# A change to a kernel

A Trainium2 kernel in raw Bass. Each change is traced through the code before it is run; then its result is given, and at the end why.

## The inputs

The reference program's inputs, by name, type and shape:

~~~text
dense_ctx: float32 [1024, 16]
ids: int32 [1024, 32]
tbl_0: float32 [12500, 32]
tbl_1: float32 [125000, 32]
tbl_2: float32 [125000, 32]
tbl_3: float32 [12500, 32]
tbl_4: float32 [1250, 32]
tbl_5: float32 [125000, 32]
tbl_6: float32 [1250, 32]
tbl_7: float32 [1000, 32]
tbl_8: float32 [1000, 32]
tbl_9: float32 [12500, 32]
tbl_10: float32 [1000, 32]
tbl_11: float32 [1000, 32]
tbl_12: float32 [12500, 32]
tbl_13: float32 [1250, 32]
tbl_14: float32 [1000, 32]
tbl_15: float32 [1250, 32]
tbl_16: float32 [1000, 32]
tbl_17: float32 [125000, 32]
tbl_18: float32 [1250, 32]
tbl_19: float32 [1250, 32]
tbl_20: float32 [125000, 32]
tbl_21: float32 [1000, 32]
tbl_22: float32 [125000, 32]
tbl_23: float32 [1250, 32]
tbl_24: float32 [1000, 32]
tbl_25: float32 [12500, 32]
tbl_26: float32 [1000, 32]
tbl_27: float32 [1250, 32]
tbl_28: float32 [1250, 32]
tbl_29: float32 [1250, 32]
tbl_30: float32 [1250, 32]
tbl_31: float32 [125000, 32]
W_top1: float32 [272, 512]
b_top1: float32 [512]
W_top2: float32 [512, 256]
b_top2: float32 [256]
W_top3: float32 [256, 1]
L0_rec_W0: float32 [1024, 128]
L0_rec_W1: float32 [4096, 128]
~~~

## The kernel

This version passes the check below. Parts that the changes do not touch are left out, as marked.

~~~python
import concourse.bass as bass
from concourse import mybir
from contextlib import ExitStack
import itertools
F32 = mybir.dt.float32
I32 = mybir.dt.int32
ALU = mybir.AluOpType
ACT = mybir.ActivationFunctionType
P = 128
N_FIELDS = 32
DIM = 32
NQ = 4
HALF = 16
SUB = 8
PAIRS = 28
THIRD = 32
MORE = 16
RTC = 2 * P + MORE
RAB = HALF * HALF
ONES = 16
SLOTS = 59
Y1T = 7
# ... lines 23 to 41 stand in the diff
    B = out.shape[0]
    ND, H1, H2 = dense_t.shape[0], w_top1.shape[2], w_top2.shape[2]
    TILES = B // P
    UNITS = 4
    UG = 8
    GROUPS = 8
    TRIOS = 3
    SLOTS_TILE = UNITS * TRIOS
# ... lines 50 to 55 stand in the diff
    KT = 56
    ctx = ExitStack()
    with ctx:
        def sb(name, shape, dt=F32):
            return ctx.enter_context(nc.sbuf_tensor(name, shape, dt))
        def ps(name, shape):
            return ctx.enter_context(nc.psum_tensor(name, shape, F32))
        def sem(name):
            return ctx.enter_context(nc.semaphore(name))
        def view(t, at, dims):
            return bass.AP(t.tensor, t.offset + at, [list(t.ap[0])] + [list(d) for d in dims])
        ident = sb("ident", [P, P])
        idc = sb("idc", [P, TILES, P // NQ], I32)
        base = sb("base", [P, 1], I32)
        rows = sb("rows", [P, TILES, P // NQ], I32)
        sym = sb("sym", [P, RTC + RAB])
        y1w = sb("y1w", [P, Y1T, P])
        wt1 = sb("wt1", [P, 2, H1])
        wt1d = sb("wt1d", [P, H1])
        wt2 = sb("wt2", [P, N1, H2])
        dT = sb("dT", [P, B])
        vec = sb("vec", [P, N1 + 2 * N2])
# ... lines 78 to 90 stand in the diff
        h2 = sb("h2", [P, N2, P])
        y = [sb(f"y{i}", [1, P]) for i in range(2)]
        w1s = TS[1][:, 0:F, :]
# ... lines 94 to 101 stand in the diff
        M = ps("M", [P, N1, P])
        const_s = sem("const_s")
        table_loaded = sem("table_loaded")
        ids_loaded = sem("ids_loaded")
        w0_loaded = sem("w0_loaded")
        y1_loaded = sem("y1_loaded")
        w1_loaded = [sem(f"w1_loaded{i}") for i in range(W1P)]
        tower_loaded = sem("tower_loaded")
        rows_made = sem("rows_made")
        zeroed = sem("zeroed")
        ones_set = sem("ones_set")
        tower_zero = sem("tower_zero")
        sym_made = sem("sym_made")
        y1w_made = sem("y1w_made")
        wt3_made = sem("wt3_made")
        gathered = [[sem(f"gathered{i}{j}") for j in range(UNITS)] for i in range(2)]
        rt_made = sem("rt_made")
# ... lines 119 to 137 stand in the diff
        y1_kept = sem("y1_kept")
        l1_made = sem("l1_made")
        l1_kept = sem("l1_kept")
        l1_also = sem("l1_also")
        l2_made = sem("l2_made")
        l2_kept = sem("l2_kept")
        l2_also = sem("l2_also")
        y_made = sem("y_made")
        y_kept = sem("y_kept")
        y_stored = [sem(f"y_stored{i}") for i in range(2)]
        def wait(eng, s, value):
# ... lines 149 to 171 stand in the diff
            if k > 0 and j < KT // Y2_PER:
                return k - 1, range(Y2_PER * j, Y2_PER * j + Y2_PER)
            return None
        def tile_at(t, step):
            k, j = divmod(t, SLOTS_TILE)
# ... lines 177 to 182 stand in the diff
            eng.dma_start(idc[:, :, :], ids).then_inc(ids_loaded, 16)
            eng.dma_start(base[:, :], bases).then_inc(ids_loaded, 16)
            eng.dma_start(sym[:, :], w0_cols[0]).then_inc(w0_loaded, 16)
            eng.dma_start(raw, w0_cols[1]).then_inc(w0_loaded, 16)
            per = F // W1P
            for i in range(W1P):
                eng.dma_start(w1s[:, per * i:per * i + per, :], w1[:, per * i:per * i + per, :]).then_inc(w1_loaded[i], 16)
            eng.dma_start(y1w[:, :, :], w0_rows[0]).then_inc(y1_loaded, 16)
            eng.dma_start(raw_y1, w0_rows[1]).then_inc(y1_loaded, 16)
            eng.dma_start(wt1[:, :, :], w_top1).then_inc(tower_loaded, 16)
            eng.dma_start(wt2[:, :, :], w_top2).then_inc(tower_loaded, 16)
            eng.dma_start(vec[:, :], vec_in).then_inc(tower_loaded, 16)
            eng.wait_ge(tower_zero, 3)
            eng.dma_start(wt1d[0:ND, :], w_dense).then_inc(tower_loaded, 16)
            eng.dma_start(dT[0:ND, :], dense_t).then_inc(tower_loaded, 16)
            for k in range(TILES):
                eng.wait_ge(y_kept, k + 1)
                eng.dma_start(out[P * k:P * k + P, :].rearrange("b o -> o b"), y[k % 2][:, :]).then_inc(y_stored[k % 2], 16)
            for par in range(2):
                eng.wait_ge(y_stored[par], 16 * (TILES // 2))
        @block.gpsimd
        def _(eng):
            eng.memset(ident[:, :], 0.0).then_inc(const_s, 1)
            eng.wait_ge(const_s, 1)
            eng.affine_select(out=ident[:, :], in_=ident[:, :], compare_op=ALU.not_equal, fill=1.0,
                              base=0, pattern=[[-1, P]], channel_multiplier=1).then_inc(const_s, 1)
            eng.wait_ge(rows_made, 1)
            for k in range(TILES):
                par = k % 2
                for unit in range(UNITS):
                    wait(eng, et_made, UNITS * (k - 2) + unit + 1)
                    for g in range(UG * unit, UG * unit + UG):
                        eng.indirect_dma_start(emb[par][:, g, :], None, table,
                                               bass.IndirectOffsetOnAxis(rows[:, k, g:g + 1], 0))\
                           .then_inc(gathered[par][unit], 16)
        @block.scalar
        def _(eng):
            def copy(dst, src):
# ... lines 221 to 256 stand in the diff
                copy(C[:, 4 * q:4 * q + 4, :].rearrange("p a l -> p (a l)"), bank).then_inc(c_kept, 1)
            def y2_copy(k):
                eng.wait_ge(y2_made, k + 1)
                wait(eng, l1_made, k)
                copy(zf[:, 1, :], WA[:, 0:P]).then_inc(y2_kept, 1)
            def y1_copy(k):
                eng.wait_ge(y1_made, k + 1)
                wait(eng, l1_made, k)
                copy(zf[:, 0, :], M[:, 0, :]).then_inc(y1_kept, 1)
            def hidden1(k):
                eng.wait_ge(l1_made, k + 1)
                wait(eng, l2_made, k)
                for a in range(N1):
                    eng.activation(h1[:, a, :], M[:, a, :], ACT.Relu, bias=vec[:, a:a + 1]).then_inc(l1_kept, 1)
            def hidden2(k):
                eng.wait_ge(l2_made, k + 1)
                wait(eng, y_made, k)
                for a in range(N2):
                    eng.activation(h2[:, a, :], M[:, a, :], ACT.Relu, bias=vec[:, N1 + a:N1 + a + 1]).then_inc(l2_kept, 1)
            def y_copy(k):
                eng.wait_ge(y_made, k + 1)
                wait(eng, y_stored[k % 2], 16 * (k // 2))
                copy(y[k % 2][:, :], M[0:1, 0, :]).then_inc(y_kept, 1)
            eng.wait_ge(const_s, 2)
# ... lines 281 to 301 stand in the diff
                pieces = y2_range(t)
                if pieces is not None and pieces[1][-1] == KT - 1:
                    y2_copy(pieces[0])
                if tile_at(t, Y1_AT) is not None:
                    y1_copy(tile_at(t, Y1_AT))
                if tile_at(t, L1_AT) is not None:
                    hidden1(tile_at(t, L1_AT))
                if tile_at(t, L2_AT) is not None:
# ... lines 310 to 315 stand in the diff
                eng.wait_ge(l1_made, END + c + 1)
                eng.activation(h1[:, c, :], L1_BANKS[c], ACT.Relu, bias=vec[:, c:c + 1]).then_inc(l1_kept, 1)
            eng.wait_ge(l2_made, END + 1)
            eng.activation(h2[:, 0, :], L2_BANKS[0], ACT.Relu, bias=vec[:, N1:N1 + 1]).then_inc(l2_kept, 1)
            y_copy(END)
        @block.vector
        def _(eng):
            def add(dst, a, b, s):
                eng.tensor_tensor(dst, a, b, ALU.add).then_inc(s, 1)
            def rt(h, col, dims):
# ... lines 326 to 429 stand in the diff
                                      ALU.mult).then_inc(z_made, 1)
                    eng.tensor_copy(view(rest, MORE, [[THIRD, GROUPS], [1, HALF]]), field(0, [[F, GROUPS], [1, HALF]]))\
                       .then_inc(z_made, 1)
            def rest_copies(u, part):
                k, unit = divmod(u, UNITS)
                ts = TS[k % 2]
                eng.wait_ge(t3_made, u + 1)
# ... lines 437 to 450 stand in the diff
            every = view(base[:, :], 0, [[0, TILES * P // NQ]])
            eng.tensor_tensor(rows[:, :, :].rearrange("p k g -> p (k g)"), idc[:, :, :].rearrange("p k g -> p (k g)"),
                              every, ALU.add).then_inc(rows_made, 1)
            for part in (wt1d[:, :], dT[:, :], wt3[:, :, :]):
                eng.memset(part, 0.0).then_inc(tower_zero, 1)
            for part in (eblk[0][:, :, :, :], eblk[1][:, :, :, :], TS[0][:, REST1, :], TS[1][:, REST1, :], TH[:, :, MORE:]):
                eng.memset(part, 0.0).then_inc(zeroed, 1)
            eng.wait_ge(w0_loaded, 16 * 2)
            eng.tensor_tensor(sym[:, :], sym[:, :], raw, ALU.add).then_inc(sym_made, 1)
# ... lines 460 to 478 stand in the diff
            eng.wait_ge(l2_made, END)
            for c in range(1, N1, 2):
                eng.wait_ge(l1_made, END + c + 1)
                eng.tensor_scalar(h1[:, c, :], L1_BANKS[c], vec[:, c:c + 1], 0.0, ALU.add, ALU.max).then_inc(l1_also, 1)
            eng.wait_ge(y_made, END)
            eng.wait_ge(l2_made, END + 2)
            eng.tensor_scalar(h2[:, 1, :], L2_BANKS[1], vec[:, N1 + 1:N1 + 2], 0.0, ALU.add, ALU.max).then_inc(l2_also, 1)
        @block.tensor
        def _(eng):
            def w0_w1(h):
# ... lines 489 to 514 stand in the diff
                k, unit = divmod(u, UNITS)
                eng.wait_ge(gathered[k % 2][unit], 16 * UG * (k // 2 + 1))
                wait(eng, z_made, NZ * u)
                for q in range(2):
                    g = UG * unit + NQ * q
                    t = eng.transpose(ET[:, P * q:P * q + P], emb[k % 2][:, g:g + NQ, :].rearrange("p g d -> p (g d)"), ident[:, :])
                t.then_inc(et_made, 1)
            def triples(t):
                u, r = divmod(t, TRIOS)
                if r == 0:
                    eng.wait_ge(z_made, NZ * (u + 1))
# ... lines 526 to 554 stand in the diff
                    m.then_inc(y2_made, 1)
# ... lines 556 to 564 stand in the diff
                m.then_inc(y1_made, 1)
            def hidden1(k):
                eng.wait_ge(y1_kept, k + 1)
                eng.wait_ge(y2_kept, k + 1)
                eng.wait_ge(tower_loaded, 16 * 5)
                for a in range(N1):
                    cols = slice(P * a, P * a + P)
                    for c in range(2):
                        eng.matmul(M[:, a, :], wt1[:, c, cols], zf[:, c, :], start=(c == 0), stop=False)
                    m = eng.matmul(M[:, a, :], wt1d[:, cols], dT[:, P * k:P * k + P], start=False, stop=True)
                m.then_inc(l1_made, 1)
            def hidden2(k):
                eng.wait_ge(l1_kept, N1 * (k + 1))
                for a in range(N2):
                    cols = slice(P * a, P * a + P)
                    for c in range(N1):
                        m = eng.matmul(M[:, a, :], wt2[:, c, cols], h1[:, c, :], start=(c == 0), stop=(c == N1 - 1))
                m.then_inc(l2_made, 1)
            def result(k):
                eng.wait_ge(l2_kept, N2 * (k + 1))
                eng.wait_ge(wt3_made, 1)
                for a in range(N2):
                    m = eng.matmul(M[:, 0, :], wt3[:, a, :], h2[:, a, :], start=(a == 0), stop=(a == N2 - 1))
                m.then_inc(y_made, 1)
            def last_tile():
                second(END, range(KT - 14))
                first(END)
                second(END, range(KT - 14, KT))
                eng.wait_ge(y1_kept, TILES)
                for a in range(N1):
                    eng.matmul(L1_BANKS[a], wt1[:, 0, P * a:P * a + P], zf[:, 0, :], start=True, stop=False)
                for a in range(N1):
                    eng.matmul(L1_BANKS[a], wt1d[:, P * a:P * a + P], dT[:, P * END:P * END + P], start=False, stop=False)
                eng.wait_ge(y2_kept, TILES)
                for a in range(N1):
                    eng.matmul(L1_BANKS[a], wt1[:, 1, P * a:P * a + P], zf[:, 1, :], start=False, stop=True).then_inc(l1_made, 1)
                for c in range(N1):
                    if c % 2 == 0:
                        eng.wait_ge(l1_kept, N1 * END + c // 2 + 1)
                    else:
                        eng.wait_ge(l1_also, c // 2 + 1)
                    for a in range(N2):
                        m = eng.matmul(L2_BANKS[a], wt2[:, c, P * a:P * a + P], h1[:, c, :], start=(c == 0), stop=(c == N1 - 1))
                        if c == N1 - 1:
                            m.then_inc(l2_made, 1)
                eng.wait_ge(l2_kept, N2 * END + 1)
                eng.matmul(M[:, 0, :], wt3[:, 0, :], h2[:, 0, :], start=True, stop=False)
                eng.wait_ge(l2_also, 1)
                eng.matmul(M[:, 0, :], wt3[:, 1, :], h2[:, 1, :], start=False, stop=True).then_inc(y_made, 1)
            eng.wait_ge(const_s, 2)
# ... lines 615 to 628 stand in the diff
                        weights(2 * (t - C_AT) + q)
                if y2_range(t) is not None:
                    second(*y2_range(t))
                if tile_at(t, Y1_AT) is not None:
                    first(tile_at(t, Y1_AT))
                if tile_at(t, L1_AT) is not None:
                    hidden1(tile_at(t, L1_AT))
                if tile_at(t, L2_AT) is not None:
                    hidden2(tile_at(t, L2_AT))
                if tile_at(t, Y_AT) is not None:
                    result(tile_at(t, Y_AT))
            last_tile()
def kernel(**inputs):
    import numpy as np
    import concourse.bacc as bacc
    from concourse.bass_utils import run_bass_kernel_spmd
    F = N_FIELDS
    ids = np.asarray(inputs["ids"])
    batch = ids.shape[0]
    w0 = np.asarray(inputs["L0_rec_W0"])
    n_out = w0.shape[1]
    across = [(a, HALF + b) for a in range(HALF) for b in range(HALF)]
    pairs = pair_columns() + across
    cols = np.zeros((2, len(pairs), n_out), w0.dtype)
    for n, (a, b) in enumerate(pairs):
        cols[0, n] = w0[F * a + b]
        if a != b:
            cols[1, n] = w0[F * b + a]
    where = {pair: n for n, pair in enumerate(pairs)}
    by_row = np.zeros((2, P, Y1T, n_out), w0.dtype)
    by_row[:, :, 0], by_row[:, :, 1] = cols[:, 0:P], cols[:, P:2 * P]
    by_row[:, 0:MORE, 2] = cols[:, 2 * P:2 * P + MORE]
    for c in range(HALF):
        for a in range(HALF):
            by_row[:, 32 * (c % 4) + MORE + a, 3 + c // 4] = cols[:, where[a, HALF + c]]
    tiles = ids.reshape(batch // P, 4, 2, 4, 4, F).transpose(3, 5, 0, 1, 2, 4).reshape(P, batch // P, P // NQ)
    tables = [np.asarray(inputs[f"tbl_{f}"]) for f in range(F)]
    starts = [0] + list(itertools.accumulate(len(t) for t in tables))[:F - 1]
    bases = np.tile(np.array(starts, ids.dtype), NQ).reshape(P, 1)
    vec = np.concatenate([np.asarray(inputs[n]).reshape(-1, P) for n in ("b_top1", "b_top2", "W_top3")]).T
    w_top1, w_top2, w1 = (np.asarray(inputs[n]) for n in ("W_top1", "W_top2", "L0_rec_W1"))
    by_partition = [w[:len(w) // P * P].reshape(-1, P, w.shape[1]).transpose(1, 0, 2) for w in (w_top1, w_top2, w1)]
    laid = {"dense_t": np.asarray(inputs["dense_ctx"]).T, "ids": tiles, "W_top1": by_partition[0], "vec": vec,
            "W_dense": w_top1[len(w_top1) // P * P:], "W_top2": by_partition[1], "W0_cols": cols.transpose(0, 2, 1),
# ... lines 673 to 684 left out
~~~

## The check

Each version is built for the chip and then run in the instruction-level simulator with its race detector on. The run must end, and the outputs must be finite and agree with the reference within bounds. A version can fail by a data race, a semaphore race, a deadlock, NaN or inf, wrong values, a read of memory that it has not written, or a refusal by the build. The simulator fills memory that was never written with NaN and refuses most reads of bytes that still belong to an earlier tile.

## Change 1, to the kernel above

~~~diff
--- before.py
+++ after.py
@@ -23,19 +23,19 @@
 def off(s):
     return sum(SUB - r for r in range(1, s))
 def pair_columns():
-    cols = [None] * (2 * P + MORE)
+    cols = [None] * RTC
+    for p in range(4):
+        f0 = SUB * p
+        for s in range(1, SUB):
+            for i in range(SUB - s):
+                cols[32 * p + off(s) + i] = (f0 + i, f0 + i + s)
+        for i in range(4):
+            cols[32 * p + PAIRS + i] = (f0 + i, f0 + i)
+            cols[2 * P + 4 * p + i] = (f0 + 4 + i, f0 + 4 + i)
     for X in range(2):
-        for e in range(2):
-            f0 = HALF * X + SUB * e
-            for s in range(1, SUB):
-                for i in range(SUB - s):
-                    cols[P * X + 32 * e + off(s) + i] = (f0 + i, f0 + i + s)
-            for i in range(4):
-                cols[P * X + 32 * e + PAIRS + i] = (f0 + i, f0 + i)
-                cols[2 * P + 4 * (2 * X + e) + i] = (f0 + 4 + i, f0 + 4 + i)
         for i in range(SUB):
             for k in range(SUB):
-                cols[P * X + 64 + SUB * i + k] = (HALF * X + i, HALF * X + SUB + k)
+                cols[P + 64 * X + SUB * i + k] = (HALF * X + i, HALF * X + SUB + k)
     return cols
 def dlrm_cin_tower(nc, dense_t, ids, bases, table, w_top1, w_dense, vec_in, w_top2, w0_cols, w0_rows, w1, out):
     F, D, L = N_FIELDS, DIM, P
@@ -50,6 +50,8 @@
     TOTAL = TILES * SLOTS_TILE
     ALL = TILES * UNITS
     C33 = F + 1
+    C17 = HALF + 1
+    EB = NQ * 2 * C17
     N1, N2 = H1 // P, H2 // P
     NZ = 11
     W1P = 8
@@ -78,13 +80,14 @@
         wt3 = sb("wt3", [P, N2, P])
         emb = [sb(f"emb{i}", [P, P // NQ, D]) for i in range(2)]
         eT = sb("eT", [P, GROUPS * F])
-        eblk = [sb(f"eblk{i}", [P, GROUPS, NQ, C33]) for i in range(2)]
-        zT = [sb(f"zT{i}", [P, GROUPS, 2 * P]) for i in range(2)]
+        eblk = [sb(f"eblk{i}", [P, GROUPS, NQ, 2 * C17]) for i in range(2)]
+        zP = [sb(f"zP{i}", [P, GROUPS, P]) for i in range(2)]
+        zQ = [sb(f"zQ{i}", [P, GROUPS, 2, 64]) for i in range(2)]
         z3 = [sb(f"z3{i}", [P, GROUPS, THIRD]) for i in range(2)]
         TS = [sb(f"TS{i}", [P, SLOTS, P]) for i in range(2)]
         RT = sb("RT", [P, F, RTC])
         RX = sb("RX", [P, F, RAB])
-        OWN = sb("OWN", [P, 2, SUB, 2, 64])
+        QC = sb("QC", [P, HALF, P])
         TH = sb("TH", [P, F, THIRD])
         zf = sb("zf", [P, 2, P])
         h1 = sb("h1", [P, N1, P])
@@ -94,8 +97,8 @@
         raw = TS[0][:, 0:5, :].rearrange("p a b -> p (a b)")[:, 0:RTC + RAB]
         raw_y1 = TS[0][:, 5:5 + Y1T, :]
         C = RX[:, :, :].rearrange("p h (x l) -> p (h x) l", l=L)
-        TA = [ps(f"TA{i}", [P, 512]) for i in range(2)]
-        TB = [ps(f"TB{i}", [P, 512]) for i in range(2)]
+        PA = [ps(f"PA{i}", [P, 512]) for i in range(2)]
+        QB = [ps(f"QB{i}", [P, 512]) for i in range(2)]
         T3 = ps("T3", [P, 512])
         ET = ps("ET", [P, 512])
         WA = ps("WA", [P, 512])
@@ -119,19 +122,23 @@
         rx_made = sem("rx_made")
         rt_kept = sem("rt_kept")
         rx_kept = sem("rx_kept")
-        first_added = sem("first_added")
-        second_added = sem("second_added")
+        own_first = [sem(f"own_first{i}") for i in range(2)]
+        own_added = [sem(f"own_added{i}") for i in range(2)]
+        early_first = sem("early_first")
+        late_first = sem("late_first")
+        added = sem("added")
         c_made = sem("c_made")
         c_kept = sem("c_kept")
         et_made = sem("et_made")
         eblk_made = sem("eblk_made")
         z_made = sem("z_made")
-        ta_made = sem("ta_made")
-        ta_kept = sem("ta_kept")
-        tb_made = sem("tb_made")
-        tb_kept = sem("tb_kept")
+        p_made = sem("p_made")
+        p_kept = sem("p_kept")
+        q_made = sem("q_made")
+        q_kept = sem("q_kept")
         t3_made = sem("t3_made")
         t3_kept = sem("t3_kept")
+        t3_also = sem("t3_also")
         y2_made = sem("y2_made")
         y2_kept = sem("y2_kept")
         y1_made = sem("y1_made")
@@ -149,23 +156,19 @@
             if value > 0:
                 eng.wait_ge(s, value)
         END = TILES - 1
-        FIRST_ADDS, SECOND_ADDS = 36, 32
         CB = KT // 4
         def trio(r):
             return range(3 * r, min(3 * r + 3, GROUPS))
-        FULL, OWNS, REST, REST1 = (0, 25), (17, 42), 50, 58
+        ACROSS, REST, REST1 = C33, 50, 58
         def slot_of(kt):
-            X, n = divmod(kt, 24)
-            if X == 2:
-                return REST + n
-            if n >= 16:
-                return OWNS[X] + n - 16
-            return FULL[X] + (1 + n if X == 0 else n)
-        Y1_SLOTS = (FULL[0], FULL[1] + HALF, REST1, REST + 4, REST + 5, REST + 6, REST + 7)
+            if kt < F:
+                return kt + (kt >= HALF)
+            return ACROSS + 1 + kt - F if kt < F + HALF else REST + kt - F - HALF
+        Y1_SLOTS = (ONES, ACROSS, REST1, REST + 4, REST + 5, REST + 6, REST + 7)
         Y2_PER = 7
         C_AT = SLOTS_TILE - CB // 2
         Y1_AT, L1_AT, L2_AT, Y_AT = 8, 9, 10, 11
-        L1_BANKS = (TA[0][:, 0:P], TA[1][:, 0:P], TB[0][:, 0:P], TB[1][:, 0:P])
+        L1_BANKS = (PA[0][:, 0:P], PA[1][:, 0:P], QB[0][:, 0:P], QB[1][:, 0:P])
         L2_BANKS = (T3[:, 0:P], ET[:, 0:P])
         def y2_range(t):
             k, j = divmod(t, SLOTS_TILE)
@@ -177,6 +180,7 @@
             if k >= 1 and j == step:
                 return k - 1
             return None
+        EARLY_AT = (8, 18)
         block = ctx.enter_context(nc.Block())
         @block.sync
         def _(eng):
@@ -221,36 +225,43 @@
                 return eng.activation(dst, src, ACT.Copy)
             def rt_copy(h):
                 eng.wait_ge(rt_made, h + 1)
-                copy(RT[:, h, :], TA[h % 2][:, 0:RTC]).then_inc(rt_kept, 1)
+                copy(RT[:, h, :], PA[h % 2][:, 0:RTC]).then_inc(rt_kept, 1)
             def rx_copy(p):
                 eng.wait_ge(rx_made, p + 1)
-                copy(RX[:, 2 * p:2 * p + 2, :].rearrange("p h x -> p (h x)"), TB[p % 2][:, :]).then_inc(rx_kept, 1)
+                copy(RX[:, 2 * p:2 * p + 2, :].rearrange("p h x -> p (h x)"), QB[p % 2][:, :]).then_inc(rx_kept, 1)
             def eblk_copy(u):
                 eng.wait_ge(et_made, u + 1)
                 wait(eng, t3_made, u - 1)
                 for v in range(NQ):
                     r = slice(DIM * v, DIM * v + DIM)
-                    dst = view(eblk[u % 2][r, :, :, :], C33 * v, [[NQ * C33, GROUPS], [HALF + 1, 2], [1, HALF]])
+                    dst = view(eblk[u % 2][r, :, :, :], 2 * C17 * v + 1, [[EB, GROUPS], [C17, 2], [1, HALF]])
                     copy(dst, ET[r, 0:GROUPS * F].rearrange("p (g x h) -> p g x h", x=2, h=HALF)).then_inc(eblk_made, 1)
                 copy(eT[:, :], ET[:, 0:GROUPS * F]).then_inc(eblk_made, 1)
-            def side_copy(X, t, made, kept):
+            def part_copy(t):
                 k, j = divmod(t, SLOTS_TILE)
                 unit, r = divmod(j, TRIOS)
                 n = NQ * len(trio(r))
                 b0 = 32 * unit + NQ * trio(r)[0]
-                bank = (TA, TB)[X][t % 2]
-                ts = TS[k % 2]
-                eng.wait_ge(made, t + 1)
+                eng.wait_ge(p_made, t + 1)
                 if j == 0:
                     wait(eng, y2_made, k - 1)
                     wait(eng, y1_made, k - 1)
-                full = HALF if X == 0 else 0
-                copy(view(ts[:, :, :], P * FULL[X] + b0, [[P, HALF + 1], [1, n]]),
-                     view(bank[:, :], full, [[1, HALF + 1], [C33, n]])).then_inc(kept, 1)
-                for e in range(2):
-                    at = (HALF + 1 if X else 0) + SUB * e
-                    copy(view(ts[64 * e:64 * e + 64, :, :], P * OWNS[X] + b0, [[P, SUB], [1, n]]),
-                         view(bank[0:64, :], at, [[1, SUB], [C33, n]])).then_inc(kept, 1)
+                copy(view(TS[k % 2][:, :, :], b0, [[P, C33], [1, n]]), view(PA[t % 2][:, :], 0, [[1, C33], [C33, n]])).then_inc(p_kept, 1)
+            def across_copy(u):
+                k, unit = divmod(u, UNITS)
+                eng.wait_ge(q_made, u + 1)
+                for x in range(2):
+                    copy(view(TS[k % 2][:, :, :], P * ACROSS + 32 * unit + HALF * x, [[P, C17], [1, HALF]]),
+                         view(QB[x][:, :], 0, [[1, C17], [C17, HALF]])).then_inc(q_kept, 1)
+            def rest_copies(u, j):
+                k, unit = divmod(u, UNITS)
+                b0 = 32 * unit + 8 * j
+                src = T3[32 * j:32 * j + 32, :]
+                eng.wait_ge(t3_made, u + 1)
+                for q in range(NQ):
+                    copy(view(TS[k % 2][32 * q:32 * q + 32, :, :], P * REST + b0, [[4 * P, 2], [P, 4], [1, 8]]),
+                         view(src, q, [[C17, 2], [4, 4], [C33, 8]])).then_inc(t3_also, 1)
+                copy(TS[k % 2][0:32, REST1, b0:b0 + 8], view(src, ONES, [[C33, 8]])).then_inc(t3_also, 1)
             def c_copy(q):
                 eng.wait_ge(c_made, q + 1)
                 bank = WA[:, :] if q % 2 else M[:, :, :].rearrange("p a b -> p (a b)")
@@ -281,21 +292,24 @@
             copy(h2[:, 0, 0:1], ident[:, 0:1]).then_inc(table_loaded, 1)
             eng.wait_ge(table_loaded, 1)
             eng.wait_ge(zeroed, 5)
-            eng.wait_ge(ones_set, 2 * NQ)
+            eng.wait_ge(ones_set, 4 * NQ)
             for h in range(F):
                 rt_copy(h)
                 if h % 2 == 1:
                     rx_copy(h // 2)
-                if h == 24:
-                    eblk_copy(0)
+                if h in EARLY_AT:
+                    eblk_copy(EARLY_AT.index(h))
             eng.wait_ge(tower_loaded, 16 * 5)
             copy(wt3[:, :, 0], vec[:, N1 + N2:]).then_inc(wt3_made, 1)
             for t in range(TOTAL):
                 u, r = divmod(t, TRIOS)
-                if r == 0 and u + 1 < ALL:
+                if r == 0 and len(EARLY_AT) <= u + 1 < ALL:
                     eblk_copy(u + 1)
-                side_copy(0, t, ta_made, ta_kept)
-                side_copy(1, t, tb_made, tb_kept)
+                part_copy(t)
+                if r == 0 and u > 0:
+                    across_copy(u - 1)
+                if r > 0 and u > 0:
+                    rest_copies(u - 1, r + 1)
                 if C_AT <= t < C_AT + CB // 2:
                     for q in range(2):
                         c_copy(2 * (t - C_AT) + q)
@@ -310,6 +324,9 @@
                     hidden2(tile_at(t, L2_AT))
                 if tile_at(t, Y_AT) is not None:
                     y_copy(tile_at(t, Y_AT))
+            across_copy(ALL - 1)
+            for j in range(2, NQ):
+                rest_copies(ALL - 1, j)
             y1_copy(END)
             y2_copy(END)
             for c in range(0, N1, 2):
@@ -326,104 +343,108 @@
                 return view(RT[:, :, :], RTC * h + col, dims)
             def rx(h, col, dims):
                 return view(RX[:, :, :], RAB * h + col, dims)
-            def own(slot, half, col, dims):
-                return view(OWN[:, :, :, :, :], P * slot + 64 * half + col, dims)
             def th(c, x, dims):
                 return view(TH[:, :, :], THIRD * c + x, dims)
-            XS = HALF * RTC + P
-            XO = SUB * P
-            def across(X):
-                return (HALF, 1) if X == 0 else (1, HALF)
-            def full_adds(X, second, part):
-                Y = 1 - X
-                f, c = across(X)
-                if part == 0:
-                    dst = rt(HALF * Y, P * X + 64, [[RTC, HALF], [SUB, SUB], [1, SUB]])
-                    src = rx(HALF * X + SUB, 0, [[c, HALF], [f, SUB], [RAB, SUB]]) if second else \
-                        rx(HALF * X, SUB * f, [[c, HALF], [RAB, SUB], [f, SUB]])
-                    add(dst, dst, src, second_added if second else first_added)
-                    return
+            def apart_across(X, e, c0, cn, second, s_done):
                 for s in range(1, SUB) if second else range(0, SUB):
                     n = SUB - s if s else 4
-                    col = off(s) if s else PAIRS
-                    dst = rt(HALF * Y, P * X + col, [[RTC, HALF], [32, 2], [1, n]])
+                    dst = rt(HALF * (1 - X) + c0, 32 * (2 * X + e) + (off(s) if s else PAIRS), [[RTC, cn], [1, n]])
                     h, other = (s, 0) if second else (0, s)
-                    src = rx(HALF * X + h, f * other, [[c, HALF], [SUB * RAB + SUB * f, 2], [RAB + f, n]])
-                    add(dst, dst, src, second_added if second else first_added)
-            def own_adds(e, second):
+                    add(dst, dst, rx(HALF * X + SUB * e + h, HALF * c0 + SUB * e + other, [[HALF, cn], [RAB + 1, n]]), s_done)
+            def both_across(X, c0, cn, second, s_done):
+                for s in range(1, SUB) if second else range(0, SUB):
+                    n = SUB - s if s else 4
+                    dst = rt(HALF * (1 - X) + c0, 64 * X + (off(s) if s else PAIRS), [[RTC, cn], [32, 2], [1, n]])
+                    h, other = (s, 0) if second else (0, s)
+                    add(dst, dst, rx(HALF * X + h, HALF * c0 + other, [[HALF, cn], [SUB * RAB + SUB, 2], [RAB + 1, n]]), s_done)
+            def cross_first(X, c0, cn, s_done):
+                dst = rt(HALF * (1 - X) + c0, P + 64 * X, [[RTC, cn], [SUB, SUB], [1, SUB]])
+                add(dst, dst, rx(HALF * X, HALF * c0 + SUB, [[HALF, cn], [RAB, SUB], [1, SUB]]), s_done)
+            def cross_second(X, c0, cn, s_done):
+                add(view(QC[:, :, :], P * c0 + 64 * X, [[P, cn], [SUB, SUB], [1, SUB]]),
+                    rt(HALF * (1 - X) + c0, P + 64 * X, [[RTC, cn], [SUB, SUB], [1, SUB]]),
+                    rx(HALF * X + SUB, HALF * c0, [[HALF, cn], [1, SUB], [RAB, SUB]]), s_done)
+            def own_adds(X, e, second):
                 f, c = (SUB, 1) if e == 0 else (1, SUB)
                 for s in range(1, SUB) if second else range(0, SUB):
                     n = SUB - s if s else 4
-                    col = 32 * e + (off(s) if s else PAIRS)
-                    dst = own(0, 1 - e, col, [[XO, 2], [P, SUB], [1, n]])
-                    one = dst if second else rt(SUB * (1 - e), col, [[XS, 2], [RTC, SUB], [1, n]])
+                    dst = rt(HALF * X + SUB * (1 - e), 32 * (2 * X + e) + (off(s) if s else PAIRS), [[RTC, SUB], [1, n]])
                     h, other = (s, 0) if second else (0, s)
-                    two = rt(SUB * e + h, 64 + f * other, [[XS, 2], [c, SUB], [RTC + f, n]])
-                    add(dst, one, two, second_added if second else first_added)
-            def own_same(X):
-                eng.tensor_copy(own(0, 0, XO * X, [[96, 2], [P, SUB], [1, 32]]),
-                                rt(HALF * X, P * X, [[SUB * RTC + 32, 2], [RTC, SUB], [1, 32]])).then_inc(second_added, 1)
+                    add(dst, dst, rt(HALF * X + SUB * e + h, P + 64 * X + f * other, [[c, SUB], [RTC + f, n]]),
+                        (own_added if second else own_first)[X])
             def rest_across(X):
-                Y = 1 - X
-                f, c = across(X)
-                add(th(HALF * Y, SUB * X, [[THIRD, HALF], [4, 2], [1, 4]]),
-                    rt(HALF * Y, 2 * P + SUB * X, [[RTC, HALF], [4, 2], [1, 4]]),
-                    rx(HALF * X + 4, 4 * f, [[c, HALF], [SUB * RAB + SUB * f, 2], [RAB + f, 4]]), first_added)
+                add(th(HALF * (1 - X), SUB * X, [[THIRD, HALF], [4, 2], [1, 4]]),
+                    rt(HALF * (1 - X), 2 * P + SUB * X, [[RTC, HALF], [4, 2], [1, 4]]),
+                    rx(HALF * X + 4, 4, [[HALF, HALF], [SUB * RAB + SUB, 2], [RAB + 1, 4]]), added)
             def rest_own(e):
                 f, c = (SUB, 1) if e == 0 else (1, SUB)
                 add(th(SUB * (1 - e), 4 * e, [[HALF * THIRD + SUB, 2], [THIRD, SUB], [1, 4]]),
                     rt(SUB * (1 - e), 2 * P + 4 * e, [[HALF * RTC + SUB, 2], [RTC, SUB], [1, 4]]),
-                    rt(SUB * e + 4, 64 + 4 * f, [[XS, 2], [c, SUB], [RTC + f, 4]]), first_added)
+                    rt(SUB * e + 4, P + 4 * f, [[HALF * RTC + 64, 2], [c, SUB], [RTC + f, 4]]), added)
             def rest_same(X):
                 eng.tensor_copy(th(HALF * X, SUB * X, [[SUB * THIRD + 4, 2], [THIRD, SUB], [1, 4]]),
-                                rt(HALF * X, 2 * P + SUB * X, [[SUB * RTC + 4, 2], [RTC, SUB], [1, 4]])).then_inc(second_added, 1)
-            def weights(t):
-                if t == 0:
+                                rt(HALF * X, 2 * P + SUB * X, [[SUB * RTC + 4, 2], [RTC, SUB], [1, 4]])).then_inc(added, 1)
+            def own_sums(X):
+                for e in range(2):
+                    own_adds(X, e, False)
+                eng.wait_ge(own_first[X], 2 * SUB)
+                for e in range(2):
+                    own_adds(X, e, True)
+            def early_sums():
+                eng.wait_ge(rt_kept, HALF + SUB)
+                eng.wait_ge(rx_kept, (HALF + SUB) // 2)
+                both_across(0, 0, SUB, False, early_first)
+                cross_first(0, 0, SUB, early_first)
+                apart_across(1, 0, 0, HALF, False, early_first)
+                cross_first(1, 0, HALF, late_first)
+                eng.wait_ge(early_first, 2 * SUB + 1)
+                both_across(0, 0, SUB, True, added)
+                cross_second(0, 0, SUB, added)
+                apart_across(1, 0, 0, HALF, True, added)
+            def late_sums(part):
+                if part == 0:
                     eng.wait_ge(rt_kept, F)
                     eng.wait_ge(rx_kept, F // 2)
+                    both_across(0, SUB, SUB, False, late_first)
+                    cross_first(0, SUB, SUB, late_first)
+                    apart_across(1, 1, 0, HALF, False, late_first)
                     for X in range(2):
-                        for part in range(2):
-                            full_adds(X, False, part)
                         rest_across(X)
-                if t == 1:
-                    for e in range(2):
-                        own_adds(e, False)
-                        rest_own(e)
-                if t == 2:
-                    eng.wait_ge(first_added, FIRST_ADDS + 2)
-                    for X in range(2):
-                        for part in range(2):
-                            full_adds(X, True, part)
+                        rest_own(X)
                         rest_same(X)
-                        own_same(X)
-                if t == 3:
-                    for e in range(2):
-                        own_adds(e, True)
+                if part == 1:
+                    own_sums(1)
+                if part == 2:
+                    eng.wait_ge(late_first, 2 * SUB + 2)
+                    both_across(0, SUB, SUB, True, added)
+                    cross_second(0, SUB, SUB, added)
+                    apart_across(1, 1, 0, HALF, True, added)
+                    cross_second(1, 0, HALF, added)
             def field(a, dims):
                 return view(ET[:, :], a, dims)
             def copied(a, dims):
                 return view(eT[:, :], a, dims)
             def products(u, part):
-                both = 2 * GROUPS
-                pairs, rest = zT[u % 2][:, :, :], z3[u % 2][:, :, :]
+                parts, sides = 4 * GROUPS, 2 * GROUPS
+                within, across, rest = zP[u % 2][:, :, :], zQ[u % 2][:, :, :, :], z3[u % 2][:, :, :]
                 def apart(s):
-                    some = [[HALF, both], [SUB, 2], [1, SUB - s]]
-                    eng.tensor_tensor(view(pairs, off(s), [[P, both], [32, 2], [1, SUB - s]]), field(0, some), copied(s, some),
+                    some = [[SUB, parts], [1, SUB - s]]
+                    eng.tensor_tensor(view(within, off(s), [[32, parts], [1, SUB - s]]), field(0, some), copied(s, some),
                                       ALU.mult).then_inc(z_made, 1)
                 if part == 0:
                     eng.wait_ge(eblk_made, (NQ + 1) * (u + 1))
                     wait(eng, t3_made, u - 1)
-                    eng.tensor_tensor(view(pairs, 64, [[P, both], [SUB, SUB], [1, SUB]]),
-                                      field(0, [[HALF, both], [1, SUB], [0, SUB]]),
-                                      copied(SUB, [[HALF, both], [0, SUB], [1, SUB]]), ALU.mult).then_inc(z_made, 1)
+                    eng.tensor_tensor(view(across, 0, [[64, sides], [SUB, SUB], [1, SUB]]),
+                                      field(0, [[HALF, sides], [1, SUB], [0, SUB]]),
+                                      copied(SUB, [[HALF, sides], [0, SUB], [1, SUB]]), ALU.mult).then_inc(z_made, 1)
                 if part == 1:
                     for s in range(1, 5):
                         apart(s)
                 if part == 2:
                     for s in range(5, SUB):
                         apart(s)
-                    some = [[HALF, both], [SUB, 2], [1, 4]]
-                    eng.tensor_tensor(view(pairs, PAIRS, [[P, both], [32, 2], [1, 4]]), field(0, some), copied(0, some),
+                    some = [[SUB, parts], [1, 4]]
+                    eng.tensor_tensor(view(within, PAIRS, [[32, parts], [1, 4]]), field(0, some), copied(0, some),
                                       ALU.mult).then_inc(z_made, 1)
                     some = [[F, GROUPS], [SUB, 4], [1, 4]]
                     eng.tensor_tensor(view(rest, 0, [[THIRD, GROUPS], [4, 4], [1, 4]]), field(4, some), copied(4, some),
@@ -437,14 +458,14 @@
                 if unit == 0 and part == 0:
                     wait(eng, y2_made, k - 1)
                     wait(eng, y1_made, k - 1)
-                for j, q in itertools.product(range(NQ), range(NQ + 1)):
-                    if (5 * j + q) // 7 != part:
+                for j, q in itertools.product(range(2), range(NQ + 1)):
+                    if (5 * j + q) // 4 != part:
                         continue
                     b0 = 32 * unit + 8 * j
                     src = T3[32 * j:32 * j + 32, :]
                     if q < NQ:
                         eng.tensor_copy(view(ts[32 * q:32 * q + 32, :, :], P * REST + b0, [[4 * P, 2], [P, 4], [1, 8]]),
-                                        view(src, q, [[HALF + 1, 2], [4, 4], [C33, 8]])).then_inc(t3_kept, 1)
+                                        view(src, q, [[C17, 2], [4, 4], [C33, 8]])).then_inc(t3_kept, 1)
                     else:
                         eng.tensor_copy(ts[0:32, REST1, b0:b0 + 8], view(src, ONES, [[C33, 8]])).then_inc(t3_kept, 1)
             eng.wait_ge(ids_loaded, 16 * 2)
@@ -460,19 +481,24 @@
             eng.wait_ge(zeroed, 5)
             for i in range(2):
                 for v in range(NQ):
-                    eng.memset(eblk[i][DIM * v:DIM * v + DIM, :, v, ONES], 1.0).then_inc(ones_set, 1)
+                    for one in (0, C17):
+                        eng.memset(eblk[i][DIM * v:DIM * v + DIM, :, v, one], 1.0).then_inc(ones_set, 1)
             eng.wait_ge(y1_loaded, 16 * 2)
             eng.tensor_tensor(y1w[:, :, :], y1w[:, :, :], raw_y1, ALU.add).then_inc(y1w_made, 1)
-            for part in range(3):
-                products(0, part)
+            for u in range(len(EARLY_AT)):
+                for part in range(3):
+                    products(u, part)
+            eng.wait_ge(rt_kept, HALF)
+            own_sums(0)
+            early_sums()
             for t in range(TOTAL):
                 u, r = divmod(t, TRIOS)
-                if u + 1 < ALL:
+                if t < TRIOS:
+                    late_sums(t)
+                if len(EARLY_AT) <= u + 1 < ALL:
                     products(u + 1, r)
                 if u > 0:
                     rest_copies(u - 1, r)
-                if t < SLOTS_TILE:
-                    weights(t)
             for part in range(3):
                 rest_copies(ALL - 1, part)
             eng.wait_ge(tower_loaded, 16 * 5)
@@ -489,26 +515,31 @@
                 if h % (F // W1P) == 0:
                     eng.wait_ge(w1_loaded[h // (F // W1P)], 16)
                 wait(eng, rt_kept, h - 1)
-                eng.matmul(TA[h % 2][:, 0:RTC], w1s[:, h, :], sym[:, 0:RTC], start=True, stop=True).then_inc(rt_made, 1)
+                eng.matmul(PA[h % 2][:, 0:RTC], w1s[:, h, :], sym[:, 0:RTC], start=True, stop=True).then_inc(rt_made, 1)
                 p, x = divmod(h, 2)
                 if x == 0:
                     wait(eng, rx_kept, p - 1)
-                m = eng.matmul(TB[p % 2][:, RAB * x:RAB * x + RAB], w1s[:, h, :], sym[:, RTC:], start=True, stop=True)
+                over = view(sym[:, :], RTC, [[1, HALF], [HALF, HALF]] if h < HALF else [[HALF, HALF], [1, HALF]])
+                m = eng.matmul(QB[p % 2][:, RAB * x:RAB * x + RAB].rearrange("p (c f) -> p c f", f=HALF), w1s[:, h, :], over,
+                               start=True, stop=True)
                 if x == 1:
                     m.then_inc(rx_made, 1)
             def weights(q):
                 bank = WA[:, :] if q % 2 else M[:, :, :].rearrange("p a b -> p (a b)")
                 if q == 0:
-                    eng.wait_ge(second_added, SECOND_ADDS + 2)
+                    eng.wait_ge(added, 4 * (SUB - 1) + 9)
+                    for X in range(2):
+                        eng.wait_ge(own_added[X], 2 * (SUB - 1))
                 wait(eng, c_kept, q - 1)
                 for x in range(4):
-                    X, n = divmod(4 * q + x, 24)
-                    if X == 2:
-                        piece = TH[:, 4 * n:4 * n + 4, :].rearrange("p c x -> p (c x)")
-                    elif n >= HALF:
-                        piece = OWN[:, X, n - HALF, :, :].rearrange("p e x -> p (e x)")
+                    kt = 4 * q + x
+                    if kt < F:
+                        piece = RT[:, kt, 0:P]
+                    elif kt < F + HALF:
+                        piece = QC[:, kt - F, :]
                     else:
-                        piece = RT[:, HALF * (1 - X) + n, P * X:P * X + P]
+                        n = 4 * (kt - F - HALF)
+                        piece = TH[:, n:n + 4, :].rearrange("p c x -> p (c x)")
                     m = eng.transpose(bank[:, P * x:P * x + P], piece, ident[:, :])
                 m.then_inc(c_made, 1)
             def emb_transposes(u):
@@ -526,29 +557,40 @@
                 if t == 0:
                     eng.wait_ge(rt_kept, F)
                     eng.wait_ge(rx_kept, F // 2)
-                for X, (bank, made, kept) in enumerate(((TA[t % 2], ta_made, ta_kept), (TB[t % 2], tb_made, tb_kept))):
-                    wait(eng, kept, 3 * (t - 1))
-                    for x, g in enumerate(trio(r)):
-                        at = NQ * C33 * x
-                        m = eng.matmul(bank[:, at:at + NQ * C33], zT[u % 2][:, g, P * X:P * X + P],
-                                       eblk[u % 2][:, g, :, :].rearrange("p v c -> p (v c)"), start=True, stop=True)
-                    m.then_inc(made, 1)
+                wait(eng, p_kept, t - 1)
+                for x, g in enumerate(trio(r)):
+                    m = eng.matmul(PA[t % 2][:, NQ * C33 * x:NQ * C33 * x + NQ * C33].rearrange("p (v c) -> p v c", c=C33),
+                                   zP[u % 2][:, g, :], eblk[u % 2][:, g, :, 1:], start=True, stop=True)
+                m.then_inc(p_made, 1)
+            def across_triples(u):
+                wait(eng, q_kept, 2 * u)
+                for g in range(GROUPS):
+                    at = NQ * C17 * (g % 4)
+                    for X in range(2):
+                        m = eng.matmul(QB[g // 4][64 * X:64 * X + 64, at:at + NQ * C17].rearrange("p (v c) -> p v c", c=C17),
+                                       zQ[u % 2][:, g, X, :], eblk[u % 2][:, g, :, C17 * (1 - X):C17 * (2 - X)],
+                                       start=True, stop=True)
+                m.then_inc(q_made, 1)
             def other_triples(u):
-                wait(eng, t3_kept, 20 * u)
+                wait(eng, t3_kept, 10 * u)
+                wait(eng, t3_also, 10 * u)
                 for x in range(2):
                     for j in range(NQ):
                         g = 2 * j + x
-                        m = eng.matmul(T3[32 * j:32 * j + 32, NQ * C33 * x:NQ * C33 * x + NQ * C33], z3[u % 2][:, g, :],
-                                       eblk[u % 2][:, g, :, :].rearrange("p v c -> p (v c)"), start=True, stop=True)
+                        at = NQ * C33 * x
+                        m = eng.matmul(T3[32 * j:32 * j + 32, at:at + NQ * C33].rearrange("p (v c) -> p v c", c=C33),
+                                       z3[u % 2][:, g, :], eblk[u % 2][:, g, :, 1:], start=True, stop=True)
                 m.then_inc(t3_made, 1)
             def second(k, pieces):
                 if pieces[0] == 0:
-                    eng.wait_ge(ta_kept, 3 * SLOTS_TILE * (k + 1))
-                    eng.wait_ge(tb_kept, 3 * SLOTS_TILE * (k + 1))
+                    eng.wait_ge(p_kept, SLOTS_TILE * (k + 1))
                     eng.wait_ge(c_kept, CB)
                     wait(eng, y2_kept, k)
-                if pieces[-1] >= 48:
-                    eng.wait_ge(t3_kept, 20 * UNITS * (k + 1))
+                if pieces[-1] >= F:
+                    eng.wait_ge(q_kept, 2 * UNITS * (k + 1))
+                if pieces[-1] >= F + HALF:
+                    eng.wait_ge(t3_kept, 10 * UNITS * (k + 1))
+                    eng.wait_ge(t3_also, 10 * UNITS * (k + 1))
                 for kt in pieces:
                     m = eng.matmul(WA[:, 0:P], C[:, kt, :], TS[k % 2][:, slot_of(kt), :], start=(kt == 0), stop=(kt == KT - 1))
                 if pieces[-1] == KT - 1:
@@ -556,9 +598,10 @@
             def first(k):
                 eng.wait_ge(y1w_made, 1)
                 eng.wait_ge(c_kept, CB)
-                eng.wait_ge(ta_kept, 3 * SLOTS_TILE * (k + 1))
-                eng.wait_ge(tb_kept, 3 * SLOTS_TILE * (k + 1))
-                eng.wait_ge(t3_kept, 20 * UNITS * (k + 1))
+                eng.wait_ge(p_kept, SLOTS_TILE * (k + 1))
+                eng.wait_ge(q_kept, 2 * UNITS * (k + 1))
+                eng.wait_ge(t3_kept, 10 * UNITS * (k + 1))
+                eng.wait_ge(t3_also, 10 * UNITS * (k + 1))
                 wait(eng, y_kept, k)
                 for x, slot in enumerate(Y1_SLOTS):
                     m = eng.matmul(M[:, 0, :], y1w[:, x, :], TS[k % 2][:, slot, :], start=(x == 0), stop=(x == Y1T - 1))
@@ -615,14 +658,15 @@
             eng.wait_ge(sym_made, 1)
             for h in range(F):
                 w0_w1(h)
-                if h == 24:
-                    emb_transposes(0)
+                if h in EARLY_AT:
+                    emb_transposes(EARLY_AT.index(h))
             for t in range(TOTAL):
                 u, r = divmod(t, TRIOS)
-                if r == 0 and u + 1 < ALL:
+                if r == 0 and len(EARLY_AT) <= u + 1 < ALL:
                     emb_transposes(u + 1)
                 triples(t)
                 if r == TRIOS - 1:
+                    across_triples(u)
                     other_triples(u)
                 if C_AT <= t < C_AT + CB // 2:
                     for q in range(2):
~~~

### Trace

1. The hunks in order.
   - `pair_columns`: within-octet pairs fill columns 0..127 (32 per octet p), cross pairs P+64X.., diagonals 256+4p+i.
   - Constants: `C17`=17, `EB`=136.
   - Buffers: `zT` splits into `zP`, `zQ`; `OWN` goes, `QC` comes; `eblk` is 34 wide. Banks are renamed PA, QB.
   - Semaphores: `own_first`, `own_added`, `early_first`, `late_first`, `added`, `p_*`, `q_*`, `t3_also`.
   - Slots: `slot_of`, `Y1_SLOTS`, `EARLY_AT`.
   - Scalar: `part_copy`, `across_copy`, `rest_copies`. Vector: new sums, products, halved `rest_copies`. Tensor: transposed `over`, `weights`, `across_triples`, waits.

2. Columns. Octet p covers off(1)=0 to off(7)=27 plus one, so 28 columns, then 4 diagonals at 28..31. Cross: 128+64X..+63. Rest: 256..271. All 272 are filled. The host puts `cols[:, 0:P]` in y1w row 0, `cols[:, P:2P]` in row 1. `Y1_SLOTS[0]` must match row 0.

3. Slots. eblk per (g,v): position 0 = one, 1..16 = x0 fields, 17 = one, 18..33 = x1 fields. `view(..., 2*C17*v+1, [[EB,8],[17,2],[1,16]])` gives 1 and 18. `eblk[..., 1:]` is 33 wide: fields 0..15, one at 16, fields 16..31 at 17..32. ONES=16 agrees. `part_copy` writes slots 0..32; slot 16 is the ones column, and `slot_of(kt)` skips it. Y1 slot ONES holds the within pairs. ACROSS=33: `across_copy` writes 33..49, REST 50..57, REST1 58, SLOTS 59. Across slot 33 must be the ones column for both halves.

4. `across_triples`: X=0 takes eblk 17..33, i.e. one then x1 fields; X=1 takes 0..16, one then x0 fields. Ones come first in both. Output partitions 64X..+63 of QB[g//4], columns 68(g%4)..+67, at most 272. `across_copy` uses `[[1,17],[17,16]]` from QB[x]: b index 4(g%4)+v, target 32*unit+16x. This fits. Are the flat operands legal? `eblk[:, g, :, a:b]` is [P,4,17], a 2-D free pattern; the output rearranges alike. Stationary is 64 columns, output starts at 0 or 64: legal column tiles. Both run full K in the same row tile, so different column tiles may share a bank. start=True clears only the quadrants written. Nothing accumulates.

5. Across contents: kt=32+c: X=0 triple (pair of x0, field 16+c); X=1 triple (pair of x1, field c). `QC[:, c, 64X..]` has h+Y-side index c. `cross_second` takes rt(HALF*(1-X)+c0, P+64X), c over the opposite half. Matches. RT[:, kt, 0:128] for kt<32 carries within pairs with h=kt, while slot kt(+1) holds field kt. Matches.

6. Symmetrisation of within-octet pairs across c in the other half. Product (i,j)·c arises from W(h=c,{i,j}), W(h=i,{j,c}), W(h=j,{i,c}). `over` for h<16: columns stored at p=c*16+f read sym offset [[1,16],[16,16]], so outer c has step 1, inner f step 16: RTC + c + 16f, pair (a=f, b=c). For h≥16 the field a of x0 is c, f is b. So rx(h,16c+f). `both_across(X,...)`: dst pair (8e+i, 8e+i+s), first: h=16X+8e+i, other f=8e+i+s: offset for e: 8*RAB+8, i: RAB+1, other=s. Correct. s=0: the diagonal (i,i) with c gets h=i once; no second. Correct. Second: h+s, other 0. Correct. Diagonal i 4..7 goes by `rest_across`: h=16X+4+8e+i, f=4+8e+i. Correct.

7. `cross_first`: dst cross col 8i+k=(16X+i,16X+8+k): h=16X+i, f=8+k. Correct, dims [RAB,8],[1,8]. `cross_second`: h=16X+8+k, f=i: [1,8] for i, [RAB,8] for k, base rx(HALF*X+SUB, HALF*c0). Correct. Operands are 3 free dims; partition plus 3 matches the earlier forms.

8. Own half: within pairs of octet e with field c in the other octet of X. First: h=16X+8e+i, pair {i+s, c}. For e=0, column 128+64X+8(i+s)+c: f=8, c=1. For e=1: 8c+(i+s): f=1, c=8. offset `f*other`, step RTC+f. Correct. dst rows HALF*X+8(1-e). Then three same-octet fields: within pairs with c in the same octet: RT unchanged, with the raw contribution from W(h=c); the sum over all kt multiplies products and is complete because W(h=i,·) products appear as themselves. Cross pairs with own-half fields have no slot: they are folded into within pairs by own_adds. Triple (i in octet0, k, k' in octet1): W(h=k', (i,k)) goes to within pair (k,k'), field i. Covered. Diagonals 4..7 by `rest_own`.

9. Do in-place updates clobber sources? `own_adds` reads RT rows of half X, columns 128+64X; `cross_first(X)` writes rows of half 1-X, columns P+64X. Disjoint. For rest_own, columns 128+64X of half X rows: never written. `view` step HALF*RTC+64 matches. `apart_across` writes rows of half 1-X, columns of octets of X; own_adds writes half X rows with columns of X. Disjoint.

10. Readiness. `own_sums(0)` needs rows 0..15: `rt_kept` ≥16. `early_sums` waits 24 and rx 12, i.e. rows 0..23. `both_across(0,0,8)` dst rows 16..23, sources rx 0..15. `apart_across(1,0,0,16)` dst rows 0..15, sources rx 16..23. `cross_first(1,0,16)` sources rx rows 16..23 (i<8), dst rows 0..15. Fine. Late e=1 uses rx 24..31 after 32/16. `cross_second(1)` reads rx 24..31: late. `cross_second(0,0,8)` reads rx 8..15 and RT 16..23: fine.

11. Semaphore counts. early_first: both 8, cross 1, apart 8 = 17 = 2*8+1. late_first: early's cross 1, both 8, cross 1, apart 8 = 18 = 2*8+2. `own_first[X]`: 16. `own_added`: 14. `added`: early 7+1+7=15; rest 6; late 7+1+7+1=16; total 37 = 4*7+9. All agree. First adds within one set write distinct columns. The late rest adds precede nothing on Vector that depends on them. `cross_second(1)` at part 2 reads the sum from early cross, covered by 18.

12. Transposes early: u=0,1 at h=8,18. `emb_transposes(1)` waits z_made NZ*1. NZ: 1+4+3+1+1+1 = 11. Is there a cycle? Vector does products(0), products(1) before own sums, after zeroed and y1 load. products(1) needs eblk_made 10; Scalar reaches eblk_copy(1) after rt_copy(18), which needs Tensor h=18; Tensor at h=18 waits z_made 11 and Scalar holds for et_made 2. Vector products(0) needs only eblk 5, after h=8. No cycle. `raw` in TS[0] is read before; zeroing of REST1 is slot 58, raw covers slots 0..4, raw_y1 5..11. w1s in TS[1] slots 0..31; Scalar's TS[1] writes come in tile 1.

    Does eblk_copy(1) for buffer 1 need `wait(t3_made,0)`: skipped. products(1): skipped. Good. Later u=2: t3_made ≥1, covering buffer 0's readers since other_triples follows across_triples on Tensor, which completes in order.

13. Loop order. Tensor `across_triples(u)` waits q_kept 2u; Scalar `across_copy(u-1)` at r=0 of unit u, before slot r=2 of u. `other_triples(u)` waits t3_kept 10u and t3_also 10u. Vector copies j=0,1: indices (5j+q)//4 give parts 0,1,2 with 4,4,2: ten. Scalar j=2,3 at r=1,2: five each, ten. At slot r=2 Tensor needs Scalar rest_copies(u-1,3), issued after part_copy(3u+2). part_copy needs p_made, issued before. Closes. First use of QB at u=0: Tensor waited rx_kept 16 at t==0.

    Scalar eblk_copy(u+1) at r=0 waits t3_made u, i.e. unit u-1, done. Tensor `emb_transposes(u+1)` waits z_made 11(u+1). For u+1=2: 22, done. Vector at t=0..2 runs late_sums only with products skipped.

    C aliases RX: c_copy(q) writes RX and is ordered after q==0's waits, which cover every rx reader. cross_second increments `added`.

14. Tile reuse. part_copy j==0 waits y2_made, y1_made k-1 for tile k-2. across_copy(first unit of k) runs after part_copy on Scalar, as does rest_copies. But across_copy(ALL-last of tile k-1) runs at j=0 of tile k: `second(k-1)` runs at t in tile k with pieces j, waits q_kept 8k when pieces reach 32 (j=4). Copy at j=0. Rest waits at pieces ≥48 (j=6), copied by j=2. Tile k=1 writes into TS[1], w1s readers finished through rt_made/rx_made.

15. PSUM sharing: T3 is read by Vector (partitions 0..63) and Scalar (64..127) at once. Different quadrants of one bank may be accessed together per the Trainium skill's PSUM page. Does the simulator hold to bank×quadrant? The eblk_copy and products both read ET: Vector waits eblk_made 5(u+1), so serial. QB: Tensor vs Scalar, semaphored. last_tile L1_BANKS use PA, QB after `first(END)` waits p_kept, q_kept all; L2_BANKS T3 and ET after t3_kept, t3_also. Fine.

16. Quadrants on Vector operands: REST copies use src partitions 32j to TS 32q, one input. Scalar likewise. Partition ranges are 32-aligned. eblk zeroing covers off-diagonal blocks and `ones_set` 2*4*2=16=4*NQ. Tensor reads ones after eblk_made, which follows Scalar's ones wait. Space: zP+zQ equals zT; QC 8 KiB replaces OWN 8 KiB; eblk grows 256 B. RT+RX are 34+32 KiB. Full per-partition bytes: sym 2112, y1w 3584, wt1/wt1d/wt2 about 12288+ (H1=512: 4096+2048, wt2 4*256*4=4096, total 10240), emb 8192, eT 1024, eblk 8704, zP/zQ 16384, z3 2048, TS 60416, RT 34816, RX 32768, QC 8192, TH 4096, zf 1024, h1 2048, h2 1024, wt3 1024, y 1024, ident 512, dT 4B. Sum ≈199232 plus dT (4096 if B=1024) plus small tensors ≈1.3 KiB.

17. Against about 208 KiB that leaves roughly 8 KiB for B=1024, and growth is 256 bytes: it fits.

18. Forecast: counts, indices and order all close. The riskiest new access is Scalar and Vector both reading T3; it closes by `src = T3[32 * j:32 * j + 32, :]` with j 0,1 against 2,3, in separate quadrants. The remaining doubt is the y1 path: y1w row 2 with REST1 from partitions 0..31 is unchanged. A pass is expected.

Verdict before the run: it passes the check (chance of passing: 80 in 100).

### Result

The version passed the check. It also gave the right result on a Trainium2 chip.

## Why change 1 passed

A near version deadlocked:

~~~text
DeadlockException: Deadlock detected!
simulate(): machine quiescent with 7 timeline(s) still parked — deadlock:
  Core 0: PE is stuck at I-3304 (EventSemaphore, just before kernel.py:543): added (Sem139) is 37 and must be >= 39. Everything found on this core that adds to it has run; DVE I-2268 (TensorTensor, kernel.py:341) is the last in program order.
  Core 0: ACT is stuck at I-1042 (Activation, kernel.py:225): c_made (Sem140) is 0 and must be >= 1. PE I-3308 (Matmult, kernel.py:543) would add 1, but comes 4 instructions after I-3304, where PE is stuck; 13 more instructions would add to it.
[cut]
~~~

From that version to this one:

~~~diff
--- before.py
+++ after.py
@@ -528,5 +528,5 @@
                 bank = WA[:, :] if q % 2 else M[:, :, :].rearrange("p a b -> p (a b)")
                 if q == 0:
-                    eng.wait_ge(added, 2 * (2 * SUB - 1) + 9)
+                    eng.wait_ge(added, 4 * (SUB - 1) + 9)
                     for X in range(2):
                         eng.wait_ge(own_added[X], 2 * (SUB - 1))
~~~

The easiest place to break is the single count that opens the transposes of the combined weights, `eng.wait_ge(added, 4 * (SUB - 1) + 9)` = 37. The increments match it:
- `early_sums` gives 7 + 1 + 7 = 15.
- `late_sums(0)` gives 2 + 2 + 2 = 6 from the three `rest_` helpers.
- `late_sums(2)` gives 7 + 1 + 7 + 1 = 16.

The second passes use `range(1, SUB)`, seven adds each. First passes go to `early_first` (17) and `late_first` (18). Vector waits for both before dependent adds, so 37 also covers the readers of `RX` before `C` overwrites it.

The near version asked for `2 * (2 * SUB - 1) + 9` = 39. Its message reads "added (Sem139) is 37 and must be >= 39", with every adder found on the core already run. PE stopped there, and ACT stopped at `c_made` 0, because the PE instruction that would add 1 comes after the stuck wait. The rule, from the code and this message, is that a wait above the total of all increments never passes.

The own sums close through `own_first[X]` = 16 and `own_added[X]` = 14. `T3` is read by Vector on partitions 0 to 63 and by Scalar on 64 to 127. The Trainium skill's PSUM page allows different quadrants of one bank at once.

The trace in hindsight. The forecast was right. Step 11 decided it: 15 + 6 + 16 = 37 = 4*7+9, the value the near run reached. Steps 6 to 10 and 12 to 14 support it; their index maps, readiness waits and reuse waits recount correctly. Two false figures stand in step 16. One is "about 12288+" for `wt1`, `wt1d` and `wt2`. The true figure is 4096 + 2048 + 4096 = 10240, which that step also prints and uses in its sum of 199232. The other is "small tensors ≈1.3 KiB": at `B` of 1024, `TILES` is 8, so `idc` and `rows` take 1024 bytes each, and with `base` (4) and `vec` (32) the small tensors take 2084 bytes. Step 17 rests on an assumed `B` of 1024, and the space left there is then about 7,400 bytes; the conclusion that it fits still holds. The result settles the open doubts in steps 15 to 18: the simulator accepted the split reads of `T3`, the build found the space, and the outputs agreed. The separate chip run also gave the right result.

To carry over. When sums are split over helpers and semaphores, recount every increment, including loops that start at 1, and compare the total with the one wait that gates the consumer. Check also that first-pass adds on other semaphores are awaited before that total can be reached.
